# A change to a kernel

A Trainium2 kernel in Tile for eight cores. Each change is traced through the code before it is run; then its result is given, and at the end why.

## The reference

~~~python
import numpy as np
import jax
import jax.numpy as jnp
def _softmax(x, axis=-1):
    return jax.nn.softmax(x, axis=axis)
def _gelu(x):
    return jax.nn.gelu(x, approximate=True)
def _silu(x):
    return jax.nn.silu(x)
def _sigmoid(x):
    return jax.nn.sigmoid(x)
def _layernorm(x, axis=-1, eps=1e-05):
    m = jnp.mean(x, axis=axis, keepdims=True)
    v = jnp.var(x, axis=axis, keepdims=True)
    return (x - m) / jnp.sqrt(v + eps)
def _scatter_add(tgt, idx, src, axis=0):
    return tgt.at[idx].add(src)
def _segment_sum(src, seg, n):
    return jax.ops.segment_sum(src, seg, n)
kernel_name = 'mk_adaln_d1_jaxref_r8_cb290e'
def setup_float32(seed: int=0):
    np.random.seed(seed)
    _w = jnp.asarray
    def _L0_attn_setup():
        import jax, jax.numpy as jnp
        import numpy as np
        B, T, DM = (1, 1024, 128)
        DS, DC, EXP = (16, 4, 2)
        DI = DM * EXP
        key = jax.random.key(0)
        ks = jax.random.split(key, 6)
        sc = lambda k, shape, s: jax.random.normal(k, shape, jnp.float32) * s
        return {'x': jax.random.normal(ks[0], (B, T, DM), jnp.float32), 'W_in': sc(ks[1], (DM, 2 * DI), 0.02), 'conv_w': sc(ks[2], (DI, 1, DC), 0.2), 'conv_b': jnp.zeros((DI,), jnp.float32), 'W_x': sc(ks[3], (DI, 2 * DS + 1), 0.02), 'A_log': jnp.log(jnp.arange(1, DS + 1, dtype=jnp.float32)), 'D': jnp.ones((DI,), jnp.float32), 'W_out': sc(ks[4], (DI, DM), 0.02)}
    _L0_attn_in = _L0_attn_setup()
    def _L0_ffn_setup():
        import jax, jax.numpy as jnp
        import numpy as np
        B, S, D = (4, 256, 128)
        E = 8
        TOPK = 2
        I = 938
        def _swiglu(x, gate_up, down):
            h = jnp.einsum('bsd,fd->bsf', x, gate_up)
            g, u = jnp.split(h, 2, axis=-1)
            return jnp.einsum('bsi,di->bsd', jax.nn.silu(g) * u, down)
        key = jax.random.key(0)
        ks = jax.random.split(key, 6)
        scale = 1.0 / np.sqrt(D)
        return {'hidden_states': jax.random.normal(ks[0], (B, S, D), dtype=jnp.float32), 'gate_weight': jax.random.normal(ks[1], (E, D), dtype=jnp.float32) * scale, 'shared_gate_up': jax.random.normal(ks[2], (2 * I, D), dtype=jnp.float32) * scale, 'shared_down': jax.random.normal(ks[3], (D, I), dtype=jnp.float32) * (1.0 / np.sqrt(I)), 'experts_gate_up': jax.random.normal(ks[4], (E, 2 * I, D), dtype=jnp.float32) * scale, 'experts_down': jax.random.normal(ks[5], (E, D, I), dtype=jnp.float32) * (1.0 / np.sqrt(I))}
    _L0_ffn_in = _L0_ffn_setup()
    _L0_c = _w((lambda *s: np.random.randn(*s).astype(np.float32) * 0.05)(16, 128))
    _L0_wmod = _w((lambda *s: np.random.randn(*s).astype(np.float32) * 0.05)(128, 6 * 128) * 128 ** (-0.5))
    _d = {'L0_attn_x': _L0_attn_in['x'], 'L0_attn_W_in': _L0_attn_in['W_in'], 'L0_attn_conv_w': _L0_attn_in['conv_w'], 'L0_attn_conv_b': _L0_attn_in['conv_b'], 'L0_attn_W_x': _L0_attn_in['W_x'], 'L0_attn_A_log': _L0_attn_in['A_log'], 'L0_attn_D': _L0_attn_in['D'], 'L0_attn_W_out': _L0_attn_in['W_out'], 'L0_ffn_gate_weight': _L0_ffn_in['gate_weight'], 'L0_ffn_shared_gate_up': _L0_ffn_in['shared_gate_up'], 'L0_ffn_shared_down': _L0_ffn_in['shared_down'], 'L0_ffn_experts_gate_up': _L0_ffn_in['experts_gate_up'], 'L0_ffn_experts_down': _L0_ffn_in['experts_down'], 'L0_c': _L0_c, 'L0_wmod': _L0_wmod}
    _x0 = _d['L0_attn_x']
    _d['L0_attn_x'] = jax.random.normal(jax.random.fold_in(jax.random.key(0), 1), (16, 256, 128), dtype=_x0.dtype)
    del _x0
    return _d
def reference_float32(L0_attn_x, L0_attn_W_in, L0_attn_conv_w, L0_attn_conv_b, L0_attn_W_x, L0_attn_A_log, L0_attn_D, L0_attn_W_out, L0_ffn_gate_weight, L0_ffn_shared_gate_up, L0_ffn_shared_down, L0_ffn_experts_gate_up, L0_ffn_experts_down, L0_c, L0_wmod):
    def _L0_attn_ref(x, W_in, conv_w, conv_b, W_x, A_log, D, W_out):
        import jax, jax.numpy as jnp
        import numpy as np
        B, T, DM = (1, 1024, 128)
        DS, DC, EXP = (16, 4, 2)
        DI = DM * EXP
        Bq, Tq, _ = x.shape
        xz = x @ W_in
        xc, z = jnp.split(xz, 2, axis=-1)
        xcT = jnp.transpose(xc, (0, 2, 1))
        conv = jax.lax.conv_general_dilated(xcT, conv_w, window_strides=(1,), padding=[(DC - 1, 0)], feature_group_count=DI)
        conv = conv + conv_b[None, :, None]
        xs = jax.nn.silu(jnp.transpose(conv, (0, 2, 1)))
        x_dbl = xs @ W_x
        delta = jax.nn.softplus(x_dbl[..., :1])
        Bp = x_dbl[..., 1:1 + DS]
        Cp = x_dbl[..., 1 + DS:]
        A = -jnp.exp(A_log)
        A_bar = jnp.exp(delta * A)
        B_bar = delta * Bp
        def step(h, inp):
            a_t, b_t, x_t, c_t = inp
            h = a_t[:, None, :] * h + b_t[:, None, :] * x_t[:, :, None]
            y_t = jnp.einsum('bdn,bn->bd', h, c_t)
            return (h, y_t)
        h0 = jnp.zeros((Bq, DI, DS), xs.dtype)
        seq = (jnp.swapaxes(A_bar, 0, 1), jnp.swapaxes(B_bar, 0, 1), jnp.swapaxes(xs, 0, 1), jnp.swapaxes(Cp, 0, 1))
        _, ys = jax.lax.scan(step, h0, seq)
        y = jnp.swapaxes(ys, 0, 1) + D * xs
        y = y * jax.nn.silu(z)
        return y @ W_out
    def _L0_ffn_ref(hidden_states, gate_weight, shared_gate_up, shared_down, experts_gate_up, experts_down):
        import jax, jax.numpy as jnp
        import numpy as np
        B, S, D = (4, 256, 128)
        E = 8
        TOPK = 2
        I = 938
        def _swiglu(x, gate_up, down):
            h = jnp.einsum('bsd,fd->bsf', x, gate_up)
            g, u = jnp.split(h, 2, axis=-1)
            return jnp.einsum('bsi,di->bsd', jax.nn.silu(g) * u, down)
        x = hidden_states
        out = _swiglu(x, shared_gate_up, shared_down)
        logits = jnp.einsum('bsd,ed->bse', x, gate_weight)
        probs = jax.nn.softmax(logits.astype(jnp.float32), axis=-1)
        top_p, sel = jax.lax.top_k(probs, TOPK)
        top_p = top_p / (jnp.sum(top_p, axis=-1, keepdims=True) + 1e-08)
        cw = jnp.sum(top_p[..., None] * jax.nn.one_hot(sel, E, dtype=top_p.dtype), axis=2)
        for e in range(E):
            y = _swiglu(x, experts_gate_up[e], experts_down[e])
            out = out + cw[..., e:e + 1] * y
        return out
    x = L0_attn_x
    mod = (_silu(L0_c) @ L0_wmod).reshape(L0_c.shape[0], 6, 1, -1)
    sa, ca, ga, sb, cb, gb = (mod[:, 0], mod[:, 1], mod[:, 2], mod[:, 3], mod[:, 4], mod[:, 5])
    ga = (2 * (ga >= 0) - 1) * jnp.maximum(jnp.abs(ga), 0.25)
    gb = (2 * (gb >= 0) - 1) * jnp.maximum(jnp.abs(gb), 0.25)
    h = _layernorm(x, axis=-1) * (1 + ca) + sa
    x = x + ga * _L0_attn_ref(h, L0_attn_W_in, L0_attn_conv_w, L0_attn_conv_b, L0_attn_W_x, L0_attn_A_log, L0_attn_D, L0_attn_W_out)
    h = _layernorm(x, axis=-1) * (1 + cb) + sb
    x = x + gb * _L0_ffn_ref(h, L0_ffn_gate_weight, L0_ffn_shared_gate_up, L0_ffn_shared_down, L0_ffn_experts_gate_up, L0_ffn_experts_down)
    return x
_drawn_inputs = setup_float32
def setup_float32(seed=0):
    import zlib
    import numpy as np
    out = dict(_drawn_inputs(seed))
    spreads = {'L0_attn_conv_b': (0.0, 0.1), 'L0_attn_D': (1.0, 0.2)}
    factors = {}
    for name, (base, spread) in spreads.items():
        noise = np.random.default_rng([zlib.crc32(name.encode()), seed]).standard_normal(out[name].shape)
        drawn = base * np.exp(spread * noise) if base else spread * noise
        out[name] = jnp.asarray(drawn.astype(out[name].dtype))
    for name, factor in factors.items():
        out[name] = (out[name] * factor).astype(out[name].dtype)
    return out
def setup_inputs():
    return {k: jnp.asarray(v).astype(jnp.bfloat16) for k, v in setup_float32(0).items()}
def reference(**inputs):
    out = reference_float32(**{k: v.astype(jnp.float32) for k, v in inputs.items()})
    return jax.tree.map(lambda v: v.astype(jnp.bfloat16), out)
~~~

## The kernel

This version passes the check below.

~~~python
import ml_dtypes
import numpy as np
import concourse.bass as bass
from concourse import mybir
from concourse.kernels.custom_comms.mesh import tile_mesh_allgather_device
BF = mybir.dt.bfloat16
F32 = mybir.dt.float32
ALU = mybir.AluOpType
AF = mybir.ActivationFunctionType
GROUPS = [list(range(8))]
I = 938
NT = 4
EPS = 1e-5
def input_shard_spec():
    r = ("core_a", "core_b", "hbm")
    return {"L0_attn_x": (r, None, None), "L0_c": (r, None)}
def _consts():
    r = np.arange(128)[:, None]
    t = np.arange(128)[None, :]
    t2 = np.arange(256)[None, :]
    p = np.arange(128)[None, :]
    parts = {}
    parts["ident"] = (r == t)
    parts["u"] = np.concatenate([(r <= t), np.ones((128, 128))], 1)
    parts["m2a"] = (r <= t) & (r // 32 == t // 32)
    parts["m2b"] = (r // 32 == t // 32)
    parts["m3a"] = (r <= t) & (r // 4 == t // 4)
    parts["m3b"] = (r // 4 == t // 4)
    parts["l1"] = np.concatenate([(r < 32 * (p // 16)), (r + 128 < 32 * (p // 16))], 1)
    parts["l2"] = -1.0 * (r % 32 < 4 * (p // 16))
    parts["l3"] = -1.0 * ((r % 4 <= p // 16) & (p < 64))
    q = np.arange(128)[:, None]
    parts["c1"] = (t2 // 32 == q // 16)
    parts["c2"] = ((t2 % 32) // 4 == q // 16)
    parts["c3"] = (t2 % 4 == q // 16) & (q < 64)
    parts["b1"] = (t2 < 32 * (q // 16))
    parts["b2"] = (t2 % 32 < 4 * (q // 16))
    parts["s1"] = 1.0 - 2.0 * (t2 < 32 * (q // 16))
    parts["s2"] = 1.0 - 2.0 * (t2 % 32 < 4 * (q // 16))
    parts["s3"] = 1.0 - 2.0 * ((t2 % 4 <= q // 16) & (q < 64))
    parts["e3"] = (r <= t) & (r // 4 == t // 4)
    off, cols, at = {}, [], 0
    for k, v in parts.items():
        v = np.asarray(v, np.float32)
        off[k] = (at, at + v.shape[1])
        at += v.shape[1]
        cols.append(v)
    return np.concatenate(cols, 1).astype(ml_dtypes.bfloat16), off
def kernel(tc, ins, outs):
    nc = tc.nc
    x_d, c_d = ins["L0_attn_x"], ins["L0_c"]
    out_d = outs[0]
    cn, off = _consts()
    cn_d = nc.inline_tensor(cn, name="masks")
    CT = cn.shape[1]
    PE, DVE, ACT, POOL, SP = nc.tensor, nc.vector, nc.scalar, nc.gpsimd, nc.sync
    with tc.sbuf_pool(name="w", bufs=1) as wp, tc.sbuf_pool(name="t", bufs=2) as tp, tc.psum_pool(name="ps", bufs=1) as pp:
        def ps(shape, dt, name, tag="b", bufs=7):
            return pp.tile(shape, dt, name=name, tag=tag, bufs=bufs)
        MAN = {mybir.EngineType.PE, mybir.EngineType.DVE, mybir.EngineType.Activation, mybir.EngineType.Pool}
        x_sb = wp.tile([128, 2, 2, 128], BF, name="x_sb")
        cst = wp.tile([128, CT], BF, name="cst")
        crow = wp.tile([2, 128], BF, name="crow")
        rows = wp.tile([13, 128], BF, name="rows")
        w_in = wp.tile([128, 512], BF, name="w_in")
        cw = wp.tile([128, 256, 4], BF, name="cw")
        wmod = wp.tile([128, 768], BF, name="wmod")
        w_x = wp.tile([128, 2, 33], BF, name="w_x")
        w_out = wp.tile([128, 2, 128], BF, name="w_out")
        m1 = off["c1"][0]
        SP.dma_start(out=x_sb[:], in_=x_d.rearrange("s (p a) d -> p s a d", a=2))
        ACT.dma_start(out=cw[:], in_=ins["L0_attn_conv_w"].rearrange("d o k -> o (d k)").broadcast_to([128, 1024]).rearrange("p (d k) -> p d k", k=4))
        SP.dma_start(out=w_in[:], in_=ins["L0_attn_W_in"][:, :])
        ACT.dma_start(out=cst[:, 0:128], in_=cn_d[:, 0:128])
        SP.dma_start(out=crow[:], in_=c_d[:, :])
        ACT.dma_start(out=wmod[:], in_=ins["L0_wmod"][:, :])
        SP.dma_start(out=rows[0:8, :], in_=ins["L0_ffn_gate_weight"][:, :])
        SP.dma_start(out=rows[8:10, :], in_=ins["L0_attn_conv_b"].rearrange("(a d) -> a d", a=2))
        SP.dma_start(out=rows[10:12, :], in_=ins["L0_attn_D"].rearrange("(a d) -> a d", a=2))
        SP.dma_start(out=rows[12:13, :].rearrange("o (j n) -> o j n", j=8), in_=ins["L0_attn_A_log"].rearrange("(o q n) -> o q n", o=1, q=1).broadcast_to([1, 8, 16]))
        SP.dma_start(out=w_x[:], in_=ins["L0_attn_W_x"].rearrange("(h d) n -> d h n", h=2))
        SP.dma_start(out=cst[:, 128:m1], in_=cn_d[:, 128:m1])
        SP.dma_start(out=cst[:, m1:CT], in_=cn_d[:, m1:CT])
        SP.dma_start(out=w_out[:], in_=ins["L0_attn_W_out"].rearrange("(h d) n -> d h n", h=2))
        def K(name):
            a, b = off[name]
            return cst[:, a:b]
        guT = wp.tile([128, 8 * 2 * I], BF, name="guT")
        sguT = wp.tile([128, 2 * I], BF, name="sguT")
        sguX = wp.tile([128, 16], BF, name="sguX")
        dnT = wp.tile([128, 8, 1024], BF, name="dnT")
        sdnT = wp.tile([128, 8, 128], BF, name="sdnT")
        sg_d, sd_d = ins["L0_ffn_shared_gate_up"], ins["L0_ffn_shared_down"]
        SP.dma_start_transpose(out=sguT[:, 0:1872], in_=sg_d[0:1872, :])
        SP.dma_start_transpose(out=sguX[:, :], in_=sg_d[1860:1876, :])
        SP.dma_start_transpose(out=sdnT[:, 0:7, :], in_=sd_d[:, 0:896])
        SP.dma_start_transpose(out=sdnT[:, 7, :], in_=sd_d[:, 810:938])
        eg = ins["L0_ffn_experts_gate_up"].rearrange("e f d -> (e f) d")
        ed = ins["L0_ffn_experts_down"].rearrange("e d i -> (e d) i")
        cuts = [0] + [((e + 1) * 2 * I + 15) // 16 * 16 for e in range(8)]
        for e in range(8):
            a, b = cuts[e], min(cuts[e + 1], 8 * 2 * I)
            SP.dma_start_transpose(out=guT[:, a:b], in_=eg[a:b, :])
            if e % 2 == 0:
                ra, rb = e * 128, (e + 2) * 128
                SP.dma_start_transpose(out=dnT[:, 0:7, ra:rb], in_=ed[ra:rb, 0:896])
                SP.dma_start_transpose(out=dnT[:, 7, ra:rb], in_=ed[ra:rb, 810:938])
        ident = K("ident")
        with tc.manual_schedule(engines=MAN):
            ACT.preload_act_table_set("natural_log_exp_and_others")
            zero = wp.tile([128, 512], BF, name="zero")
            DVE.memset(zero[:], 0.0)
            epst = wp.tile([128, 1], F32, name="epst")
            DVE.memset(epst[:], EPS)
            hT = wp.tile([128, 2, 259], BF, name="hT")
            POOL.memset(hT[:, :, 0:3], 0.0)
            halfneg = wp.tile([128, 2], F32, name="halfneg")
            POOL.memset(halfneg[:], -0.5)
            pw = pp.tile([128, 512], F32, name="pw", tag="pw", bufs=1)
            def warm(n, cols=512):
                for _ in range(n):
                    PE.matmul(out=pw[:, 0:cols], lhsT=zero[:, 0:128], rhs=zero[:, 0:cols], start=True, stop=True)
            warm(7)
            pr = ps([128, 2], BF, "pr")
            PE.transpose(out=pr[:], in_=crow[:], identity=ident[0:2, 0:2])
            warm(2)
            mv1 = wp.tile([128, NT, 2], F32, name="mv1")
            def stats(srcs, mv, i0):
                sts = []
                for t in srcs:
                    st = tp.tile([128, 6], F32, name="st", bufs=4)
                    DVE.bn_stats(out=st[:], in_=t)
                    sts.append(st)
                for j, st in enumerate(sts):
                    DVE.bn_aggr(out=mv[:, i0 + j, :], in_=st[:])
            rs1 = wp.tile([128, NT], F32, name="rs1")
            ex = wp.tile([128, 2], F32, name="ex")
            sc = wp.tile([128, 2], BF, name="sc")
            scb = wp.tile([128, 2, 128], BF, name="scb")
            wk = wp.tile([128, 4, 256], BF, name="wk")
            xn = wp.tile([128, NT, 128], BF, name="xn")
            pt = [ps([128, 2, 128], BF, f"pt{s}") for s in range(2)]
            for k in range(4):
                POOL.tensor_tensor(out=wk[:, k, :], in0=w_in[:, 0:256], in1=cw[:, :, k], op=ALU.mult)
            def rstd1(s):
                sl = slice(2 * s, 2 * s + 2)
                ACT.activation(out=rs1[:, sl], in_=mv1[:, sl, 1], func=AF.Ln, bias=epst[:])
                ACT.activation(out=rs1[:, sl], in_=rs1[:, sl], func=AF.Exp, scale=-0.5)
            def norm1(i):
                DVE.tensor_scalar(out=xn[:, i, :], in0=x_sb[:, i // 2, i % 2, :], scalar1=mv1[:, i, 0:1], scalar2=rs1[:, i:i + 1], op0=ALU.subtract, op1=ALU.mult)
                PE.transpose(out=pt[i // 2][:, i % 2, :], in_=xn[:, i, :], identity=ident)
            stats([x_sb[:, 0, i, :] for i in range(2)], mv1, 0)
            rstd1(0)
            stats([x_sb[:, 1, i, :] for i in range(2)], mv1, 2)
            rstd1(1)
            ACT.activation(out=ex[:], in_=pr[:], func=AF.Exp, scale=-1.0)
            norm1(0)
            norm1(1)
            DVE.tensor_scalar(out=ex[:], in0=ex[:], scalar1=1.0, scalar2=None, op0=ALU.add)
            DVE.reciprocal(out=ex[:], in_=ex[:])
            DVE.tensor_tensor(out=sc[:], in0=ex[:], in1=pr[:], op=ALU.mult)
            warm(1)
            pm = ps([128, 4, 2], F32, "pm")
            for k, c0 in enumerate((0, 128, 384, 512)):
                PE.matmul(out=pm[:, k, :], lhsT=wmod[:, c0:c0 + 128], rhs=sc[:], start=True, stop=True)
            norm1(2)
            norm1(3)
            sa = wp.tile([128, 4, 2], F32, name="sa")
            DVE.tensor_copy(out=sa[:, 0::2, :], in_=pm[:, 0::2, :])
            DVE.tensor_scalar(out=sa[:, 1::2, :], in0=pm[:, 1::2, :], scalar1=1.0, scalar2=None, op0=ALU.add)
            for s in range(2):
                DVE.tensor_scalar(out=hT[:, s, 3:259].rearrange("d (p a) -> d p a", a=2), in0=pt[s][:].rearrange("d a p -> d p a"), scalar1=sa[:, 1, s:s + 1], scalar2=sa[:, 0, s:s + 1], op0=ALU.mult, op1=ALU.add)
            pr2 = ps([128, 13], BF, "pr2")
            PE.transpose(out=pr2[:], in_=rows[:], identity=ident[0:13, 0:13])
            nA = wp.tile([128, 1], F32, name="nA")
            ACT.activation(out=nA[:], in_=pr2[:, 12:13], func=AF.Exp)
            ACT.preload_act_table_set("silu_and_others")
            colv = wp.tile([128, 13], F32, name="colv")
            gwT = wp.tile([128, 8], BF, name="gwT")
            DVE.tensor_copy(out=colv[:], in_=pr2[:])
            DVE.tensor_copy(out=scb[:], in_=sc[:].unsqueeze(2).broadcast_to([128, 2, 128]))
            DVE.tensor_copy(out=gwT[:], in_=pr2[:, 0:8])
            DVE.tensor_scalar(out=nA[:], in0=nA[:], scalar1=-1.0, scalar2=None, op0=ALU.mult)
            cvb, dvec = colv[:, 8:10], colv[:, 10:12]
            xsT = wp.tile([128, 2, 512], BF, name="xsT")
            szT = wp.tile([128, 2, 512], BF, name="szT")
            wbc = wp.tile([128, 2, 2, 8, 16], BF, name="wbc")
            for s in range(2):
                for h in range(2):
                    pc = ps([128, 256], F32, "pc")
                    for k in range(4):
                        PE.matmul(out=pc[:], lhsT=wk[:, k, h * 128:(h + 1) * 128], rhs=hT[:, s, k:k + 256], start=(k == 0), stop=(k == 3))
                    ACT.activation(out=xsT[:, h, s * 256:(s + 1) * 256], in_=pc[:], func=AF.Silu, bias=cvb[:, h:h + 1])
            for b in range(2):
                for h in range(2):
                    DVE.tensor_copy(out=wbc[:, h, b, :, :], in_=w_x[:, h, 1 + 16 * b:17 + 16 * b].unsqueeze(1).broadcast_to([128, 8, 16]))
            ACT.preload_act_table_set("natural_log_exp_and_others")
            dgD = wp.tile([128, 2, 128], BF, name="dgD")
            for h in range(2):
                DVE.tensor_scalar(out=dgD[:, h, :], in0=ident, scalar1=dvec[:, h:h + 1], scalar2=None, op0=ALU.mult)
            gB = wp.tile([128, 2, 2, 128], F32, name="gB")
            wo = wp.tile([128, 2, 2, 128], BF, name="wo")
            graw = wp.tile([128, 2, 2, 128], F32, name="graw")
            for s in range(2):
                pb = ps([128, 512], F32, "pb")
                PE.matmul(out=pb[:], lhsT=scb[:, s, :], rhs=wmod[:, 256:768], start=True, stop=True)
                DVE.tensor_copy(out=graw[:, s, 0, :], in_=pb[:, 0:128])
                DVE.tensor_copy(out=graw[:, s, 1, :], in_=pb[:, 384:512])
            pd = ps([128, NT], F32, "pd")
            for i in range(NT):
                for h in range(2):
                    PE.matmul(out=pd[:, i:i + 1], lhsT=xsT[:, h, i * 128:(i + 1) * 128], rhs=w_x[:, h, 0:1], start=(h == 0), stop=(h == 1))
            dmin = wp.tile([128, NT], F32, name="dmin")
            DVE.tensor_scalar(out=dmin[:], in0=pd[:], scalar1=30.0, scalar2=None, op0=ALU.min)
            ACT.activation(out=dmin[:], in_=dmin[:], func=AF.Exp)
            ACT.activation(out=dmin[:], in_=dmin[:], func=AF.Ln, bias=1.0)
            BC = wp.tile([128, 3, 2, 512], BF, name="BC")
            Bb = BC[:, 2, 0, :]
            Cb = wp.tile([128, 512], BF, name="Cb")
            pbc = []
            for b in (1, 0):
                pbc = ps([128, 512], F32, f"pbc{b}")
                for h in range(2):
                    PE.matmul(out=pbc[:], lhsT=wbc[:, h, b, :, :].rearrange("p a b -> p (a b)"), rhs=xsT[:, h, :], start=(h == 0), stop=(h == 1))
                DVE.tensor_copy(out=(Cb[:] if b else Bb), in_=pbc[:])
            pxt = ps([128, NT, 256], BF, "pxt")
            for i in range(NT):
                for h in range(2):
                    PE.transpose(out=pxt[:, i, h * 128:(h + 1) * 128], in_=xsT[:, h, i * 128:(i + 1) * 128], identity=ident)
            def masked(eng, srct, key, l, b):
                eng.tensor_tensor(out=BC[:, l, b, :].rearrange("p (s t) -> p s t", s=2), in0=srct.rearrange("p (s t) -> p s t", s=2), in1=K(key).unsqueeze(1).broadcast_to([128, 2, 256]), op=ALU.mult)
            masked(POOL, Cb[:], "c3", 2, 1)
            masked(POOL, Bb, "b2", 1, 0)
            dl = wp.tile([128, NT], F32, name="dl")
            dlb = wp.tile([128, NT], BF, name="dlb")
            DVE.tensor_tensor(out=dl[:], in0=dmin[:], in1=pd[:], op=ALU.max)
            DVE.tensor_copy(out=dlb[:], in_=dl[:])
            LL = wp.tile([128, NT, 256], BF, name="LL")
            l2a = off["l2"][0]
            xsd = wp.tile([128, NT, 256], BF, name="xsd")
            for i in range(2):
                ACT.mul(out=LL[:, i, :], in_=cst[:, l2a:l2a + 256], mul=dl[:, i:i + 1])
            DVE.tensor_tensor(out=LL[:, 2:4, :], in0=cst[:, l2a:l2a + 256].unsqueeze(1).broadcast_to([128, 2, 256]), in1=dlb[:, 2:4].unsqueeze(2).broadcast_to([128, 2, 256]), op=ALU.mult)
            def dB(i):
                return dlb[:, i:i + 1].broadcast_to([128, 128])
            l1 = K("l1")
            pR = ps([128, 2], F32, "pR")
            for s in range(2):
                for a in range(2):
                    PE.matmul(out=pR[:, s:s + 1], lhsT=l1[:, a * 128:(a + 1) * 128], rhs=dlb[:, 2 * s + a:2 * s + a + 1], start=(a == 0), stop=(a == 1))
            R1 = wp.tile([128, 2], F32, name="R1")
            DVE.tensor_copy(out=R1[:], in_=pR[:])
            pv1 = ps([128, 2, 256], F32, "pv1")
            for s in range(2):
                PE.matmul(out=pv1[:, s, :], lhsT=dB(2 * s), rhs=K("u"), start=True, stop=False)
                PE.matmul(out=pv1[:, s, 128:256], lhsT=dB(2 * s + 1), rhs=K("u")[:, 0:128], start=False, stop=True)
            v = [wp.tile([128, 2, 256], F32, name=f"v{l}") for l in range(3)]
            pv = {}
            for l in (2, 1):
                pv[l] = ps([128, NT, 128], F32, f"pv{l + 1}")
                for i in range(NT):
                    PE.matmul(out=pv[l][:, i, :], lhsT=dB(i), rhs=K(f"m{l + 1}a"), start=True, stop=False)
                    PE.matmul(out=pv[l][:, i, :], lhsT=LL[:, i, (l - 1) * 128:l * 128], rhs=K(f"m{l + 1}b"), start=False, stop=True)
            E = [wp.tile([128, 512], BF, name=f"E{l}") for l in range(3)]
            BCS = [wp.tile([128, 2, 512], BF, name=f"BCS{l}") for l in range(3)]
            def absv(l):
                ACT.activation(out=v[l][:], in_=pv[l][:].rearrange("p (s a) b -> p s (a b)", s=2), func=AF.Abs)
            def expo(l):
                ACT.activation(out=E[l][:], in_=v[l][:].rearrange("p s t -> p (s t)"), func=AF.Exp, scale=nA[:])
            def scaled(l):
                DVE.tensor_tensor(out=BCS[l][:], in0=E[l][:].unsqueeze(1).broadcast_to([128, 2, 512]), in1=BC[:, l, :, :], op=ALU.mult)
            def xscale(i):
                if i < 2:
                    ACT.mul(out=xsd[:, i, :], in_=pxt[:, i, :], mul=dl[:, i:i + 1])
                else:
                    DVE.tensor_scalar(out=xsd[:, i, :], in0=pxt[:, i, :], scalar1=dl[:, i:i + 1], scalar2=None, op0=ALU.mult)
            xscale(0)
            for s in range(2):
                DVE.scalar_tensor_tensor(out=v[0][:, s, :], in0=pv1[:, s, :], scalar=R1[:, s:s + 1], in1=K("s1"), op0=ALU.subtract, op1=ALU.mult)
            absv(2)
            expo(2)
            masked(DVE, Bb, "b1", 0, 0)
            masked(DVE, Cb[:], "c1", 0, 1)
            expo(0)
            scaled(2)
            masked(DVE, Cb[:], "c2", 1, 1)
            absv(1)
            scaled(0)
            expo(1)
            xscale(1)
            warm(3)
            def bs(l, a, b):
                return BCS[l][:, 0, a:b]
            def cs(l, a, b):
                return BCS[l][:, 1, a:b]
            p3 = ps([128, NT, 128], F32, "p3")
            for i in range(NT):
                PE.matmul(out=p3[:, i, :], lhsT=bs(2, i * 128, i * 128 + 128), rhs=cs(2, i * 128, i * 128 + 128), start=True, stop=True)
            t3 = wp.tile([128, NT, 128], F32, name="t3")
            p12 = [ps([128, 384], F32, f"p12{s}") for s in range(2)]
            for s in range(2):
                t0 = s * 256
                PE.matmul(out=p12[s][:, 0:256], lhsT=bs(0, t0, t0 + 128), rhs=cs(0, t0, t0 + 256), start=True, stop=False, skip_group_check=True)
                PE.matmul(out=p12[s][:, 256:384], lhsT=bs(0, t0 + 128, t0 + 256), rhs=cs(0, t0 + 128, t0 + 256), start=False, stop=False, skip_group_check=True)
            pz = []
            for h in range(2):
                pz.append(ps([128, 2, 256], F32, "pz"))
                PE.matmul(out=pz[h][:], lhsT=w_in[:, 256 + h * 128:384 + h * 128], rhs=hT[:, :, 3:259], start=True, stop=True)
            ACT.preload_act_table_set("silu_and_others")
            DVE.tensor_tensor(out=t3[:], in0=p3[:], in1=K("e3").unsqueeze(1).broadcast_to([128, NT, 128]), op=ALU.mult)
            scaled(1)
            for s in range(2):
                t0 = s * 256
                for a in range(2):
                    for b in range(4):
                        c0 = t0 + a * 128 + b * 32
                        o0 = 256 * a + b * 32
                        PE.matmul(out=p12[s][b * 32:b * 32 + 32, o0:o0 + 32], lhsT=bs(1, c0, c0 + 32), rhs=cs(1, c0, c0 + 32), start=False, stop=True, skip_group_check=True, tile_position=(0, 32 * b))
            xscale(2)
            xscale(3)
            MT = wp.tile([128, 2, 384], BF, name="MT")
            py = [ps([128, 2, 256], F32, f"py{s}") for s in range(2)]
            for s in range(2):
                DVE.tensor_tensor(out=MT[:, s, :].rearrange("p (a b) -> p a b", b=128)[:, 0::2, :], in0=p12[s][:].rearrange("p (a b) -> p a b", b=128)[:, 0::2, :], in1=t3[:, 2 * s:2 * s + 2, :], op=ALU.add)
                ACT.copy(out=MT[:, s, 128:256], in_=p12[s][:, 128:256])
            for h in range(2):
                ACT.activation(out=szT[:, h, :], in_=pz[h][:].rearrange("p a b -> p (a b)"), func=AF.Silu)
            yT = wp.tile([128, 2, 512], BF, name="yT")
            for s in range(2):
                for h in range(2):
                    PE.matmul(out=py[s][:, h, :], lhsT=dgD[:, h, :], rhs=xsT[:, h, s * 256:s * 256 + 256], start=True, stop=False, skip_group_check=True)
            for s in range(2):
                for h in range(2):
                    hs = slice(h * 128, h * 128 + 128)
                    PE.matmul(out=py[s][:, h, :], lhsT=xsd[:, 2 * s, hs], rhs=MT[:, s, 0:256], start=False, stop=False, skip_group_check=True)
                    PE.matmul(out=py[s][:, h, 128:256], lhsT=xsd[:, 2 * s + 1, hs], rhs=MT[:, s, 256:384], start=False, stop=True, skip_group_check=True)
            sg = wp.tile([128, 2, 2, 128], F32, name="sg")
            for gi in range(2):
                gr, gs = graw[:, :, gi, :], sg[:, :, gi, :]
                POOL.tensor_scalar(out=gs, in0=gr, scalar1=0.0, scalar2=2.0, op0=ALU.is_ge, op1=ALU.mult)
                POOL.tensor_scalar(out=gs, in0=gs, scalar1=-1.0, scalar2=None, op0=ALU.add)
                POOL.tensor_tensor(out=gr, in0=gr, in1=gs, op=ALU.mult)
                POOL.tensor_scalar(out=gr, in0=gr, scalar1=0.25, scalar2=None, op0=ALU.max)
                POOL.tensor_tensor(out=gB[:, :, gi, :], in0=gr, in1=gs, op=ALU.mult)
                if gi == 0:
                    for s in range(2):
                        POOL.tensor_tensor(out=wo[:, s, :, :], in0=w_out[:], in1=gB[:, s, 0, :].unsqueeze(1).broadcast_to([128, 2, 128]), op=ALU.mult)
            x1 = wp.tile([128, NT, 128], F32, name="x1")
            po = [ps([128, 2, 128], F32, f"po{s}") for s in range(2)]
            mv2 = wp.tile([128, NT, 2], F32, name="mv2")
            rs2 = wp.tile([128, NT], F32, name="rs2")
            ve = wp.tile([128, NT], F32, name="ve")
            h2 = wp.tile([128, NT, 128], BF, name="h2")
            h2T = wp.tile([128, 512], BF, name="h2T")
            def gate(s):
                DVE.tensor_tensor(out=yT[:, :, s * 256:s * 256 + 256], in0=py[s][:], in1=szT[:, :, s * 256:s * 256 + 256], op=ALU.mult)
                for a in range(2):
                    for h in range(2):
                        PE.matmul(out=po[s][:, a, :], lhsT=yT[:, h, s * 256 + a:s * 256 + 256:2], rhs=wo[:, s, h, :], start=(h == 0), stop=(h == 1))
            def resid(s):
                DVE.tensor_tensor(out=x1[:, 2 * s:2 * s + 2, :], in0=po[s][:], in1=x_sb[:, s, :, :], op=ALU.add)
                stats([x1[:, 2 * s + a, :] for a in range(2)], mv2, 2 * s)
                POOL.tensor_scalar(out=ve[:, 2 * s:2 * s + 2], in0=mv2[:, 2 * s:2 * s + 2, 1], scalar1=EPS, scalar2=None, op0=ALU.add)
                POOL.tensor_tensor(out=rs2[:, 2 * s:2 * s + 2], in0=ve[:, 2 * s:2 * s + 2], in1=halfneg[:], op=ALU.pow)
            def norm2(s):
                ph = ps([128, 2, 128], BF, "ph")
                for a in range(2):
                    i = 2 * s + a
                    DVE.tensor_scalar(out=h2[:, i, :], in0=x1[:, i, :], scalar1=mv2[:, i, 0:1], scalar2=rs2[:, i:i + 1], op0=ALU.subtract, op1=ALU.mult)
                    PE.transpose(out=ph[:, a, :], in_=h2[:, i, :], identity=ident)
                ACT.activation(out=h2T[:, s * 256:s * 256 + 256], in_=ph[:].rearrange("p a b -> p (a b)"), func=AF.Identity, scale=sa[:, 3, s:s + 1], bias=sa[:, 2, s:s + 1])
            gate(0)
            gate(1)
            resid(0)
            resid(1)
            norm2(0)
            norm2(1)
            POOL.tensor_copy(out=sguT[:, 1872:1876], in_=sguX[:, 12:16])
            POOL.memset(sdnT[0:86, 7, :], 0.0)
            for e in range(0, 8, 2):
                POOL.memset(dnT[0:86, 7, e * 128:e * 128 + 256], 0.0)
        pl = ps([128, NT, 8], F32, "pl")
        for i in range(NT):
            PE.matmul(out=pl[:, i, :], lhsT=h2T[:, i * 128:(i + 1) * 128], rhs=gwT[:], start=True, stop=True)
        lg = wp.tile([128, NT, 8], F32, name="lg")
        DVE.tensor_copy(out=lg[:], in_=pl[:])
        m8 = wp.tile([128, NT, 8], F32, name="m8")
        for i in range(NT):
            DVE.max(out=m8[:, i, :], in_=lg[:, i, :])
        sel = wp.tile([128, NT, 8], F32, name="sel")
        DVE.tensor_tensor(out=sel[:], in0=lg[:], in1=m8[:, :, 1:2].broadcast_to([128, NT, 8]), op=ALU.is_ge)
        ee = wp.tile([128, NT, 8], F32, name="ee")
        DVE.tensor_tensor(out=ee[:], in0=lg[:], in1=m8[:, :, 0:1].broadcast_to([128, NT, 8]), op=ALU.subtract)
        ACT.activation(out=ee[:], in_=ee[:], func=AF.Tanh, scale=0.5)
        en = wp.tile([128, NT, 8], F32, name="en")
        DVE.tensor_scalar(out=en[:], in0=ee[:], scalar1=-1.0, scalar2=1.0, op0=ALU.mult, op1=ALU.add)
        DVE.reciprocal(out=en[:], in_=en[:])
        DVE.scalar_tensor_tensor(out=ee[:], in0=ee[:], scalar=1.0, in1=en[:], op0=ALU.add, op1=ALU.mult)
        cwt = wp.tile([128, NT, 8], F32, name="cwt")
        DVE.tensor_tensor(out=cwt[:], in0=ee[:], in1=sel[:], op=ALU.mult)
        zs = wp.tile([128, 2, NT], F32, name="zs")
        DVE.tensor_reduce(out=zs[:, 0, :], in_=ee[:], axis=mybir.AxisListType.X, op=ALU.add)
        DVE.tensor_reduce(out=zs[:, 1, :], in_=cwt[:], axis=mybir.AxisListType.X, op=ALU.add)
        DVE.scalar_tensor_tensor(out=zs[:, 0, :], in0=zs[:, 0, :], scalar=1e-8, in1=zs[:, 1, :], op0=ALU.mult, op1=ALU.add)
        DVE.reciprocal(out=zs[:, 0, :], in_=zs[:, 0, :])
        DVE.tensor_tensor(out=cwt[:], in0=cwt[:], in1=zs[:, 0, :].unsqueeze(2).broadcast_to([128, NT, 8]), op=ALU.mult)
        acc = wp.tile([128, NT, 128], F32, name="acc")
        for e in range(9):
            if e == 0:
                gu, gb0, dn = sguT, 0, lambda c: sdnT[:, c, :]
            else:
                gu, gb0 = guT, (e - 1) * 2 * I
                dn = lambda c, e=e: dnT[:, c, (e - 1) * 128:e * 128]
            hh = tp.tile([128, 8, 512], BF, name="hh")
            for c in range(8):
                c0 = c * 128 if c < 7 else 810
                pg = ps([128, 512], F32, "pg")
                pu = ps([128, 512], F32, "pu")
                PE.matmul(out=pg[:], lhsT=gu[:, gb0 + c0:gb0 + c0 + 128], rhs=h2T[:], start=True, stop=True)
                PE.matmul(out=pu[:], lhsT=gu[:, gb0 + I + c0:gb0 + I + c0 + 128], rhs=h2T[:], start=True, stop=True)
                sl = tp.tile([128, 512], BF, name="sl", bufs=3)
                ACT.activation(out=sl[:], in_=pg[:], func=AF.Silu)
                DVE.tensor_tensor(out=hh[:, c, :], in0=pu[:], in1=sl[:], op=ALU.mult)
            py2 = ps([128, NT, 128], F32, "py2")
            for i in range(NT):
                for c in range(8):
                    PE.matmul(out=py2[:, i, :], lhsT=hh[:, c, i * 128:(i + 1) * 128], rhs=dn(c), start=(c == 0), stop=(c == 7))
                if e == 0:
                    DVE.tensor_copy(out=acc[:, i, :], in_=py2[:, i, :])
                else:
                    DVE.scalar_tensor_tensor(out=acc[:, i, :], in0=py2[:, i, :], scalar=cwt[:, i, e - 1:e], in1=acc[:, i, :], op0=ALU.mult, op1=ALU.add)
        fin = wp.tile([128, NT, 128], BF, name="fin")
        for i in range(NT):
            DVE.tensor_tensor(out=acc[:, i, :], in0=acc[:, i, :], in1=gB[:, i // 2, 1, :], op=ALU.mult)
            DVE.tensor_tensor(out=fin[:, i, :], in0=acc[:, i, :], in1=x1[:, i, :], op=ALU.add)
        allf = wp.tile([128, 8, NT * 128], BF, name="allf")
        tile_mesh_allgather_device(tc, allf[:], fin[:].rearrange("p a b -> p (a b)"), "R p f -> S p R f", replica_groups=GROUPS)
        for r in range(8):
            SP.dma_start(out=out_d[2 * r:2 * r + 2].rearrange("s (p a) d -> p s a d", a=2), in_=allf[:, r, :].rearrange("p (s a d) -> p s a d", s=2, a=2))
~~~

## The check

Each version is built for the chip and then run in the instruction-level simulator with its race detector on. The run must end, and the outputs must be finite and agree with the reference within bounds. A version can fail by a data race, a semaphore race, a deadlock, NaN or inf, wrong values, a read of memory that it has not written, or a refusal by the build. The simulator fills memory that was never written with NaN and refuses most reads of bytes that still belong to an earlier tile. Tile gives a tile its slot at its first write; tiles of one tag take their slots in the order in which the code first writes them, while other ready work may be reordered; a deadlock over slots is found when the kernel is built.

## Change 1, to the kernel above

~~~diff
--- before.py
+++ after.py
@@ -11,6 +11,7 @@
 I = 938
 NT = 4
 EPS = 1e-5
+CAP = 96
 def input_shard_spec():
     r = ("core_a", "core_b", "hbm")
     return {"L0_attn_x": (r, None, None), "L0_c": (r, None)}
@@ -39,6 +40,8 @@
     parts["s2"] = 1.0 - 2.0 * (t2 % 32 < 4 * (q // 16))
     parts["s3"] = 1.0 - 2.0 * ((t2 % 4 <= q // 16) & (q < 64))
     parts["e3"] = (r <= t) & (r // 4 == t // 4)
+    parts["us"] = (r < t)
+    parts["iota"] = np.broadcast_to((np.arange(CAP * 8) // 8 + 1)[None, :], (128, CAP * 8))
     off, cols, at = {}, [], 0
     for k, v in parts.items():
         v = np.asarray(v, np.float32)
@@ -120,6 +123,9 @@
             def warm(n, cols=512):
                 for _ in range(n):
                     PE.matmul(out=pw[:, 0:cols], lhsT=zero[:, 0:128], rhs=zero[:, 0:cols], start=True, stop=True)
+            P = wp.tile([128, NT, 128, 8], BF, name="P")
+            POOL.memset(P[:, 0:2, CAP:128, :], 0.0)
+            POOL.memset(P[:, 2:4, 0:128 - CAP, :], 0.0)
             warm(7)
             pr = ps([128, 2], BF, "pr")
             PE.transpose(out=pr[:], in_=crow[:], identity=ident[0:2, 0:2])
@@ -379,60 +385,164 @@
             POOL.memset(sdnT[0:86, 7, :], 0.0)
             for e in range(0, 8, 2):
                 POOL.memset(dnT[0:86, 7, e * 128:e * 128 + 256], 0.0)
-        pl = ps([128, NT, 8], F32, "pl")
-        for i in range(NT):
-            PE.matmul(out=pl[:, i, :], lhsT=h2T[:, i * 128:(i + 1) * 128], rhs=gwT[:], start=True, stop=True)
-        lg = wp.tile([128, NT, 8], F32, name="lg")
-        DVE.tensor_copy(out=lg[:], in_=pl[:])
-        m8 = wp.tile([128, NT, 8], F32, name="m8")
-        for i in range(NT):
-            DVE.max(out=m8[:, i, :], in_=lg[:, i, :])
-        sel = wp.tile([128, NT, 8], F32, name="sel")
-        DVE.tensor_tensor(out=sel[:], in0=lg[:], in1=m8[:, :, 1:2].broadcast_to([128, NT, 8]), op=ALU.is_ge)
-        ee = wp.tile([128, NT, 8], F32, name="ee")
-        DVE.tensor_tensor(out=ee[:], in0=lg[:], in1=m8[:, :, 0:1].broadcast_to([128, NT, 8]), op=ALU.subtract)
-        ACT.activation(out=ee[:], in_=ee[:], func=AF.Tanh, scale=0.5)
-        en = wp.tile([128, NT, 8], F32, name="en")
-        DVE.tensor_scalar(out=en[:], in0=ee[:], scalar1=-1.0, scalar2=1.0, op0=ALU.mult, op1=ALU.add)
-        DVE.reciprocal(out=en[:], in_=en[:])
-        DVE.scalar_tensor_tensor(out=ee[:], in0=ee[:], scalar=1.0, in1=en[:], op0=ALU.add, op1=ALU.mult)
-        cwt = wp.tile([128, NT, 8], F32, name="cwt")
-        DVE.tensor_tensor(out=cwt[:], in0=ee[:], in1=sel[:], op=ALU.mult)
-        zs = wp.tile([128, 2, NT], F32, name="zs")
-        DVE.tensor_reduce(out=zs[:, 0, :], in_=ee[:], axis=mybir.AxisListType.X, op=ALU.add)
-        DVE.tensor_reduce(out=zs[:, 1, :], in_=cwt[:], axis=mybir.AxisListType.X, op=ALU.add)
-        DVE.scalar_tensor_tensor(out=zs[:, 0, :], in0=zs[:, 0, :], scalar=1e-8, in1=zs[:, 1, :], op0=ALU.mult, op1=ALU.add)
-        DVE.reciprocal(out=zs[:, 0, :], in_=zs[:, 0, :])
-        DVE.tensor_tensor(out=cwt[:], in0=cwt[:], in1=zs[:, 0, :].unsqueeze(2).broadcast_to([128, NT, 8]), op=ALU.mult)
-        acc = wp.tile([128, NT, 128], F32, name="acc")
-        for e in range(9):
-            if e == 0:
-                gu, gb0, dn = sguT, 0, lambda c: sdnT[:, c, :]
-            else:
-                gu, gb0 = guT, (e - 1) * 2 * I
-                dn = lambda c, e=e: dnT[:, c, (e - 1) * 128:e * 128]
-            hh = tp.tile([128, 8, 512], BF, name="hh")
-            for c in range(8):
+            acc = pp.tile([128, NT, 128], F32, name="acc", tag="pw", bufs=1)
+            pl = ps([128, NT, 8], F32, "pl")
+            for i in range(NT):
+                PE.matmul(out=pl[:, i, :], lhsT=h2T[:, i * 128:(i + 1) * 128], rhs=gwT[:], start=True, stop=True)
+            lg = wp.tile([128, NT, 8], F32, name="lg")
+            DVE.tensor_copy(out=lg[:], in_=pl[:])
+            m8 = wp.tile([128, NT, 8], F32, name="m8")
+            for i in range(NT):
+                DVE.max(out=m8[:, i, :], in_=lg[:, i, :])
+            sel = wp.tile([128, NT, 8], BF, name="sel")
+            DVE.tensor_tensor(out=sel[:], in0=lg[:], in1=m8[:, :, 1:2].broadcast_to([128, NT, 8]), op=ALU.is_ge)
+            ee = wp.tile([128, NT, 8], F32, name="ee")
+            DVE.tensor_tensor(out=ee[:], in0=lg[:], in1=m8[:, :, 0:1].broadcast_to([128, NT, 8]), op=ALU.subtract)
+            hs_ = wp.tile([128, 8, 512], BF, name="hs_")
+            def shared_up(c):
                 c0 = c * 128 if c < 7 else 810
                 pg = ps([128, 512], F32, "pg")
                 pu = ps([128, 512], F32, "pu")
-                PE.matmul(out=pg[:], lhsT=gu[:, gb0 + c0:gb0 + c0 + 128], rhs=h2T[:], start=True, stop=True)
-                PE.matmul(out=pu[:], lhsT=gu[:, gb0 + I + c0:gb0 + I + c0 + 128], rhs=h2T[:], start=True, stop=True)
+                PE.matmul(out=pg[:], lhsT=sguT[:, c0:c0 + 128], rhs=h2T[:], start=True, stop=True)
+                PE.matmul(out=pu[:], lhsT=sguT[:, I + c0:I + c0 + 128], rhs=h2T[:], start=True, stop=True)
                 sl = tp.tile([128, 512], BF, name="sl", bufs=3)
                 ACT.activation(out=sl[:], in_=pg[:], func=AF.Silu)
-                DVE.tensor_tensor(out=hh[:, c, :], in0=pu[:], in1=sl[:], op=ALU.mult)
-            py2 = ps([128, NT, 128], F32, "py2")
-            for i in range(NT):
+                return c, pu, sl
+            def shared_mul(t):
+                c, pu, sl = t
+                DVE.tensor_tensor(out=hs_[:, c, :], in0=pu[:], in1=sl[:], op=ALU.mult)
+            def shared_down(i):
                 for c in range(8):
-                    PE.matmul(out=py2[:, i, :], lhsT=hh[:, c, i * 128:(i + 1) * 128], rhs=dn(c), start=(c == 0), stop=(c == 7))
+                    PE.matmul(out=acc[:, i, :], lhsT=hs_[:, c, i * 128:(i + 1) * 128], rhs=sdnT[:, c, :], start=(c == 0), stop=False, skip_group_check=True)
+            u0 = shared_up(0)
+            prk = ps([128, NT, 8], F32, "prk")
+            PE.matmul(out=prk[:].rearrange("p a b -> p (a b)"), lhsT=K("us"), rhs=sel[:].rearrange("p a b -> p (a b)"), start=True, stop=False, skip_group_check=True)
+            PE.matmul(out=prk[:, 1::2, :], lhsT=K("u")[:, 128:256], rhs=sel[:, 0::2, :], start=False, stop=True, skip_group_check=True)
+            u1 = shared_up(1)
+            shared_mul(u0)
+            k1 = wp.tile([128, NT, 8], BF, name="k1")
+            DVE.scalar_tensor_tensor(out=k1[:], in0=prk[:], scalar=1.0, in1=sel[:], op0=ALU.add, op1=ALU.mult)
+            iota = K("iota").rearrange("p (j e) -> p j e", e=8)
+            def onehot(i):
+                o = (128 - CAP) * (i // 2)
+                DVE.tensor_tensor(out=P[:, i, o:o + CAP, :], in0=iota, in1=k1[:, i, :].unsqueeze(1).broadcast_to([128, CAP, 8]), op=ALU.is_equal)
+            XT = wp.tile([128, 8, 2, CAP], BF, name="XT")
+            def gather(s, j0, j1, eng):
+                o = (128 - CAP) * s
+                px = ps([128, (j1 - j0) * 8], F32, "px")
+                for a in range(2):
+                    PE.matmul(out=px[:], lhsT=h2[:, 2 * s + a, :], rhs=P[:, 2 * s + a, o + j0:o + j1, :].rearrange("p j e -> p (j e)"), start=(a == 0), stop=(a == 1))
+                dst = XT[:, :, s, j0:j1].rearrange("d e j -> d j e")
+                srcv = px[:].rearrange("d (j e) -> d j e", e=8)
+                if eng is ACT:
+                    ACT.activation(out=dst, in_=srcv, func=AF.Identity, scale=sa[:, 3, s:s + 1], bias=sa[:, 2, s:s + 1])
+                else:
+                    DVE.tensor_scalar(out=dst, in0=srcv, scalar1=sa[:, 3, s:s + 1], scalar2=sa[:, 2, s:s + 1], op0=ALU.mult, op1=ALU.add)
+            onehot(0)
+            shared_mul(u1)
+            u2 = shared_up(2)
+            onehot(1)
+            shared_mul(u2)
+            u3 = shared_up(3)
+            gather(0, 0, 64, ACT)
+            onehot(2)
+            shared_mul(u3)
+            gather(0, 64, CAP, DVE)
+            u4 = shared_up(4)
+            onehot(3)
+            shared_mul(u4)
+            u5 = shared_up(5)
+            gather(1, 0, 64, ACT)
+            shared_mul(u5)
+            u6 = shared_up(6)
+            gather(1, 64, CAP, DVE)
+            shared_mul(u6)
+            u7 = shared_up(7)
+            shared_mul(u7)
+            ACT.activation(out=ee[:], in_=ee[:], func=AF.Tanh, scale=0.5)
+            en = wp.tile([128, NT, 8], F32, name="en")
+            DVE.tensor_scalar(out=en[:], in0=ee[:], scalar1=-1.0, scalar2=1.0, op0=ALU.mult, op1=ALU.add)
+            DVE.reciprocal(out=en[:], in_=en[:])
+            DVE.scalar_tensor_tensor(out=ee[:], in0=ee[:], scalar=1.0, in1=en[:], op0=ALU.add, op1=ALU.mult)
+            cwt = wp.tile([128, NT, 8], F32, name="cwt")
+            DVE.tensor_tensor(out=cwt[:], in0=ee[:], in1=sel[:], op=ALU.mult)
+            zs = wp.tile([128, 2, NT], F32, name="zs")
+            DVE.tensor_reduce(out=zs[:, 0, :], in_=ee[:], axis=mybir.AxisListType.X, op=ALU.add)
+            DVE.tensor_reduce(out=zs[:, 1, :], in_=cwt[:], axis=mybir.AxisListType.X, op=ALU.add)
+            DVE.scalar_tensor_tensor(out=zs[:, 0, :], in0=zs[:, 0, :], scalar=1e-8, in1=zs[:, 1, :], op0=ALU.mult, op1=ALU.add)
+            DVE.reciprocal(out=zs[:, 0, :], in_=zs[:, 0, :])
+            cwb = wp.tile([128, NT, 8], BF, name="cwb")
+            DVE.tensor_tensor(out=cwb[:], in0=cwt[:], in1=zs[:, 0, :].unsqueeze(2).broadcast_to([128, NT, 8]), op=ALU.mult)
+            cws = wp.tile([128, 8, 2], F32, name="cws")
+            def slot_weights():
+                pcw = ps([128, 8, 2], F32, "pcw")
+                for e in range(8):
+                    for s in range(2):
+                        for a in range(2):
+                            PE.matmul(out=pcw[:, e, s:s + 1], lhsT=P[:, 2 * s + a, :, e], rhs=cwb[:, 2 * s + a, e:e + 1], start=(a == 0), stop=(a == 1))
+                DVE.tensor_copy(out=cws[:], in_=pcw[:])
+            W2 = 2 * CAP
+            hhs, PTs = {}, {}
+            def up(e, q):
+                if q == 0:
+                    hhs[e] = tp.tile([128, 8, W2], BF, name="hh")
+                pg = ps([128, 2, W2], F32, "pg")
+                pu = ps([128, 2, W2], F32, "pu")
+                rhs = XT[:, e, :, :].rearrange("d s j -> d (s j)")
+                for t, b in ((pg, 0), (pu, I)):
+                    for k in range(2):
+                        c = 2 * q + k
+                        c0 = e * 2 * I + b + (c * 128 if c < 7 else 810)
+                        PE.matmul(out=t[:, k, :], lhsT=guT[:, c0:c0 + 128], rhs=rhs, start=True, stop=True)
+                sl = tp.tile([128, 2, W2], BF, name="sle", bufs=3)
+                ACT.activation(out=sl[:], in_=pg[:], func=AF.Silu)
+                DVE.tensor_tensor(out=hhs[e][:, 2 * q:2 * q + 2, :], in0=pu[:], in1=sl[:], op=ALU.mult)
+            def dispatch_T(e):
+                ptr = ps([128, NT, 128], BF, "ptr")
+                for i in range(NT):
+                    PE.transpose(out=ptr[:, i, :], in_=P[:, i, :, e], identity=ident)
+                PTs[e] = tp.tile([128, NT, 128], BF, name="PT", bufs=3)
+                DVE.tensor_copy(out=PTs[e][:], in_=ptr[:])
+            ys = {}
+            def down(e):
+                py2 = ps([128, 2, 128], F32, "py2")
+                ys[e] = tp.tile([128, 2, 128], BF, name="ye")
+                for w in range(2):
+                    o = w * (W2 - 128)
+                    for c in range(8):
+                        PE.matmul(out=py2[:, w, :], lhsT=hhs[e][:, c, o:o + 128], rhs=dnT[:, c, e * 128:e * 128 + 128], start=(c == 0), stop=(c == 7))
+                for w in range(2):
+                    ACT.mul(out=ys[e][:, w, :], in_=py2[:, w, :], mul=cws[:, e, w:w + 1])
+            def combine(e, s):
+                for a in range(2):
+                    i = 2 * s + a
+                    PE.matmul(out=acc[:, i, :], lhsT=PTs[e][:, i, :], rhs=ys[e][:, s, :], start=False, stop=(e == 7), skip_group_check=True)
+            for e in range(8):
+                up(e, 0)
                 if e == 0:
-                    DVE.tensor_copy(out=acc[:, i, :], in_=py2[:, i, :])
+                    shared_down(0)
+                    shared_down(1)
                 else:
-                    DVE.scalar_tensor_tensor(out=acc[:, i, :], in0=py2[:, i, :], scalar=cwt[:, i, e - 1:e], in1=acc[:, i, :], op0=ALU.mult, op1=ALU.add)
-        fin = wp.tile([128, NT, 128], BF, name="fin")
-        for i in range(NT):
-            DVE.tensor_tensor(out=acc[:, i, :], in0=acc[:, i, :], in1=gB[:, i // 2, 1, :], op=ALU.mult)
-            DVE.tensor_tensor(out=fin[:, i, :], in0=acc[:, i, :], in1=x1[:, i, :], op=ALU.add)
+                    down(e - 1)
+                up(e, 1)
+                if e == 0:
+                    shared_down(2)
+                    shared_down(3)
+                    slot_weights()
+                dispatch_T(e)
+                up(e, 2)
+                if e:
+                    combine(e - 1, 0)
+                    combine(e - 1, 1)
+                up(e, 3)
+            down(7)
+            fin = wp.tile([128, NT, 128], BF, name="fin")
+            gate_t = wp.tile([128, NT, 128], F32, name="gate_t")
+            for s in range(2):
+                combine(7, s)
+                sl2 = slice(2 * s, 2 * s + 2)
+                DVE.tensor_tensor(out=gate_t[:, sl2, :], in0=acc[:, sl2, :], in1=gB[:, s, 1, :].unsqueeze(1).broadcast_to([128, 2, 128]), op=ALU.mult)
+                DVE.tensor_tensor(out=fin[:, sl2, :], in0=gate_t[:, sl2, :], in1=x1[:, sl2, :], op=ALU.add)
         allf = wp.tile([128, 8, NT * 128], BF, name="allf")
         tile_mesh_allgather_device(tc, allf[:], fin[:].rearrange("p a b -> p (a b)"), "R p f -> S p R f", replica_groups=GROUPS)
         for r in range(8):
~~~

### Trace

**Step 1, the hunks in order.**
- `CAP = 96`; constants `us` (128 columns) and `iota` (768 columns) are appended to `cst`, 1792 more bytes per partition.
- `P` [128,4,128,8] BF (8192 bytes) with two POOL memsets.
- The routing block moves inside the manual schedule. `acc` becomes a PSUM tile on tag "pw" (one 2 KiB bank), and `sel` becomes BF.
- The shared expert is split into `shared_up`, `shared_mul` and `shared_down`; `prk`, `k1`, `onehot`, `gather` and `XT` are new.
- `slot_weights`, `up`, `dispatch_T`, `down` and `combine` replace the expert loop. `combine` adds into `acc` in PSUM.
- The final gate goes through `gate_t`.

**Step 2, constants and space.** `cst[:, m1:CT]` uses the new CT, so the added columns are loaded by the last mask DMA. `iota` holds 1 to 96, exact in BF. `hh` shrinks from 2 × 8192 to 2 × 3072 bytes, while `P` and `hs_` add 8192 each. Growth is small.

**Step 3, is all of `P` written before it is read?** For i = 0, 1, `o` = 0: `onehot` writes slots 0:96 and the memset writes 96:128. For i = 2, 3, `o` = 32: `onehot` writes 32:128 and the memset `0:128 - CAP` writes 0:32. The 128 slots are covered for all four tiles.

**Step 4, ranks.** `us[r,t] = (r < t)` gives the count of earlier chosen tokens in the tile. The second matmul adds the total of tile 0 to tile 1 and of tile 2 to tile 3 through `[:, 1::2, :]`. Its bits were set by the first matmul over all 32 columns, and no other `start=True` enters that bank in between, so it accumulates. `k1 = (rank + 1) * sel` is 0 for unchosen tokens and matches no `iota` entry.

Can a rank pass 96? The mean load is 256 × 2 / 8 = 64 per expert and sample, with a spread near 7; 96 lies over four spreads out. Norms of the gate rows shift the mean a little, leaving a small risk.

**Step 5, gather and windows.** `px` is at most 64 × 8 = 512 F32, one bank. Empty slots become the bias `sa[:, 2]`, finite, and their weight is zero. Window 0 takes flat slots 0:128; rows 96:128 belong to sample 1 but `P` is zero there for sample 0. Window 1 starts at 64; row r is sample-1 slot r − 32, and `P` for sample 1 stores slot j at 32 + j = r. The indices agree.

**Step 6, slots of tag "b" and order.** `u0` holds two banks, `prk` one, `u1` two: five of seven when `shared_mul(u0)` runs. Later, one pending `pu` plus `px` or the next pair stays under seven. In the loop every `pg`, `pu`, `ptr` and `py2` is read right after its matmuls. For e = 4, `hh` reuses the slot of e = 2, whose `down(2)` ran in trip 3. `PT` has three buffers and `ye` two, with `combine(e - 1, ...)` in trip e; no wait points forward. `acc` takes the "pw" slot after the last `warm(3)`, which precedes `p3`, so that release does not depend on later code.

**Step 7, operands.** `h2` and strided `P` columns are SBUF stationary operands; `us` and `sel` are both BF. `scalar_tensor_tensor` for `k1` has one PSUM input. No POOL instruction touches PSUM. Transposes write a BF `ptr` from BF input.

**Step 8, does `acc` keep the shared expert's sum?** `acc` is [128,4,128] F32 = 2048 bytes: all four tiles lie in one bank, on all four quadrants. `shared_down(i)` runs `start=(c == 0), stop=False`. The Trainium skill's PSUM page states that the first-matmul flag clears written bits over the whole 2 KiB bank in the written quadrants, not only over its output columns, and that a later matmul without it overwrites where the bit is clear.

By hand:
- `shared_down(0)`, c = 0 clears the bank, then c = 0 to 7 sum into columns 0:128; those bits are set.
- `shared_down(1)`, c = 0 clears the bank again, columns 0:128 included. The data stays; the bits are gone. Columns 128:256 are then set.
- `shared_down(2)` and `shared_down(3)` do the same. At the end only columns 384:512 have bits set.

Then `combine(0, 0)` in trip e = 1 runs `start=False` on `acc[:, 0, :]`. The bits are clear, so expert 0's output overwrites the shared sum. The same befalls `acc[:, 1, :]` and, in `combine(0, 1)`, `acc[:, 2, :]`. Tile 3 accumulates correctly. From e = 1 on the bits are set and experts 1 to 7 add up. `skip_group_check=True` removes a complaint and does not alter the bits.

**Step 9, could something restore those bits or hide the loss?** Between `shared_down(3)` and `combine(0, 0)`, no matmul writes `acc`. DVE and ACT writes would not set bits in any case, and there are none. The lost term has entries near 0.4, and `gb` is at least 0.25 in magnitude, so the output shifts by roughly 0.1 on values near 1, in three tiles of four. That exceeds BF rounding by far; the check's exact bounds are not printed.

The unchanged `py` code has a similar shape: `h = 1` starts after `h = 0` and both are added to later. There the affected term is D times a small `xs`, gated by a small `silu(z)` and passed through `W_out` at 0.02, so its loss is about 1e-3 or below. Its passing therefore says nothing against the clearing rule. `p12`, whose columns 256:384 are first written with `start=False`, is written as if the clear covered the bank.

**Step 10, remaining places.** In `slot_weights` each (e, s) column finishes both matmuls before the next start, so later clears do no harm. `down` finishes window 0's eight matmuls before window 1 starts. The final DVE read of `acc` for s = 0 and `combine(7, 1)` share a bank; Tile serializes that pair.

**Step 11, weighing.** The certain fault is step 8: three tiles should lose the shared expert's contribution on any schedule, with finite numbers and no error. The overflow of 96 slots is only a remote second. The forecast is wrong values; the remaining doubt is the unseen bounds and the simulator's exact extent of the clear.

Verdict before the run: it gives wrong values (chance of passing: 16 in 100).

### Result

The version gave wrong values.

~~~text
AssertionError: relative error 1.261079e-01 > 2e-2
assert 0.12610786976876345 < 0.02
~~~

## Trying a fix

Step 8 found it: the relative error 0.12610786976876345, over the 0.02 bound, matches shared expert sums lost from three tiles of `acc`. Only `shared_down`'s very first matmul may clear the bank. The `py` lines of step 9 share the slip for `h = 0`.

~~~diff
--- before.py
+++ after.py
@@ -335,5 +335,5 @@
             for s in range(2):
                 for h in range(2):
-                    PE.matmul(out=py[s][:, h, :], lhsT=dgD[:, h, :], rhs=xsT[:, h, s * 256:s * 256 + 256], start=True, stop=False, skip_group_check=True)
+                    PE.matmul(out=py[s][:, h, :], lhsT=dgD[:, h, :], rhs=xsT[:, h, s * 256:s * 256 + 256], start=(h == 0), stop=False, skip_group_check=True)
             for s in range(2):
                 for h in range(2):
@@ -414,5 +414,5 @@
             def shared_down(i):
                 for c in range(8):
-                    PE.matmul(out=acc[:, i, :], lhsT=hs_[:, c, i * 128:(i + 1) * 128], rhs=sdnT[:, c, :], start=(c == 0), stop=False, skip_group_check=True)
+                    PE.matmul(out=acc[:, i, :], lhsT=hs_[:, c, i * 128:(i + 1) * 128], rhs=sdnT[:, c, :], start=(i == 0 and c == 0), stop=False, skip_group_check=True)
             u0 = shared_up(0)
             prk = ps([128, NT, 8], F32, "prk")
~~~

One clear now opens the `acc` bank. Tiles 1 to 3 overwrite at c = 0 because their bits are clear, and every `combine` adds to a kept sum. `py` behaves likewise, as `p12` already does. No space, slot or wait changes. The remaining risk is a second error hidden behind the first: a rank above 96 drops a token's expert, and bf16 weights and expert outputs round more. Both look small against 0.02. Chance of passing: 88 in 100.

The patched version passed the check.

The pass confirms that the shared sums survive once `start=(i == 0 and c == 0)` opens the bank; the patched version was not run on a chip. The patch cures the fault and gives up no overlap and no part of the change. The `py` hunk was not tested alone, so its effect is not proven. In the forecast, "a rank above 96": `k1` adds 1, so a rank of exactly 96 is dropped too.

## Why change 1 failed

The PSUM page of the Trainium skill gives the deciding rule: the first-matmul flag clears written bits over the whole 2 KiB bank in the written quadrants, and a later matmul without it overwrites where the bit is clear. Before the change, each tile of `py2` finished its eight matmuls before the next start, and DVE summed the experts in SBUF. The rule is measured on trn2, so a chip would lose the same sums (not run).

The trace in hindsight. Step 8 decided it and holds. Steps 8 and 9 are the deciding steps; `prk`, `slot_weights` and `down` are sound as traced.

Step 9's sizes ("entries near 0.4", "roughly 0.1") were estimated without a run; the measured relative error is of that order. Its figure for the `py` loss, "about 1e-3 or below", is also an estimate, which no printed run isolates.

Step 4's secondary risk, a rank of 96 or more, is in the patched version unchanged. Its pass shows only that on these inputs any such overflow stays within the bounds. The pass also agrees with a clear that covers the whole bank: tiles 1 to 3 of `acc` and `h = 1` of `py` now rely on it.

To carry over. When several column groups share one 2 KiB PSUM bank in the same 32-partition quadrants, check that no group's `start=True` comes after another group's first matmul if that other group still receives `start=False` matmuls later.
